# A change to a kernel

A Trainium2 kernel in Tile. Each change is traced through the code before it is run; then its result is given, and at the end why.

## The inputs

From the reference program:

~~~python
kernel_name = 'mk_adj_preln_d2_adj_512_d5d6c1'
def setup_inputs(seed: int = 0):
    np.random.seed(seed)
    _w = jnp.asarray
    def _rec_inputs():
        import jax
        import jax.numpy as jnp
        _gk = jax.random.key(seed)
        x = -0.0002928 + 1 * jax.random.normal(jax.random.fold_in(_gk, 1), (64, 256, 512), jnp.float32)
        _w = (1.0 + jnp.arange(256, dtype=jnp.float32)) ** -0.5
        _w = _w / _w.mean()
        _pij = jnp.clip(0.0625 * _w[:, None] * _w[None, :], 0.0, 1.0)
        _a = jax.random.uniform(jax.random.fold_in(_gk, 2), (256, 256)) < _pij
        _af = _a.astype(jnp.float32)
        adj = _af
        return x, adj
    x, adj = _rec_inputs()
    def _L0_gnn_setup():
        import jax, jax.numpy as jnp
        import numpy as np
        B, N, D, H = (4, 2048, 512, 8)
        HD = D // H
        key = jax.random.key(seed)
        ks = jax.random.split(key, 10)
        x = jax.random.normal(ks[0], (B, N, D), dtype=jnp.float32)
        adj = (jax.random.uniform(ks[1], (N, N)) < 0.1).astype(jnp.float32)
        s = 1.0 / np.sqrt(D)
        Wq = jax.random.normal(ks[2], (D, D), dtype=jnp.float32) * s
        Wk = jax.random.normal(ks[3], (D, D), dtype=jnp.float32) * s
        Wv = jax.random.normal(ks[4], (D, D), dtype=jnp.float32) * s
        Wo = jax.random.normal(ks[5], (D, D), dtype=jnp.float32) * s
        bq = jnp.zeros((D,), jnp.float32)
        bk = jnp.zeros((D,), jnp.float32)
        bv = jnp.zeros((D,), jnp.float32)
        bo = jnp.zeros((D,), jnp.float32)
        return {'x': x, 'adj': adj, 'Wq': Wq, 'bq': bq, 'Wk': Wk, 'bk': bk, 'Wv': Wv, 'bv': bv, 'Wo': Wo, 'bo': bo}
    _L0_gnn_all = _L0_gnn_setup()
    _L0_gnn_in = {k: v for k, v in _L0_gnn_all.items() if k in ('Wq', 'bq', 'Wk', 'bk', 'Wv', 'bv', 'Wo', 'bo', )}
    del _L0_gnn_all
    def _L1_gnn_setup():
        import jax, jax.numpy as jnp
        import numpy as np
        ALPHA = 0.2
        key = jax.random.key(seed)
        k0, k1, k2, k3 = jax.random.split(key, 4)
        B, N, C, F = (64, 1024, 512, 512)
        x = jax.random.normal(k0, (B, N, C), dtype=jnp.float32)
        W = jax.random.normal(k1, (C, F), dtype=jnp.float32) * (1.414 / np.sqrt(C + F))
        a = jax.random.normal(k2, (2 * F, 1), dtype=jnp.float32) * (1.414 / np.sqrt(2 * F + 1))
        beta = jnp.ones((1,), dtype=jnp.float32)
        mask = (jax.random.uniform(k3, (N, N)) < 0.3).astype(jnp.float32)
        return {'x': x, 'W': W, 'a': a, 'beta': beta, 'mask': mask}
    _L1_gnn_all = _L1_gnn_setup()
    _L1_gnn_in = {k: v for k, v in _L1_gnn_all.items() if k in ('W', 'a', 'beta', )}
    del _L1_gnn_all
    return {
        "x": x,
        "adj": adj,
        "L0_gnn_Wq": _L0_gnn_in["Wq"],
        "L0_gnn_bq": _L0_gnn_in["bq"],
        "L0_gnn_Wk": _L0_gnn_in["Wk"],
        "L0_gnn_bk": _L0_gnn_in["bk"],
        "L0_gnn_Wv": _L0_gnn_in["Wv"],
        "L0_gnn_bv": _L0_gnn_in["bv"],
        "L0_gnn_Wo": _L0_gnn_in["Wo"],
        "L0_gnn_bo": _L0_gnn_in["bo"],
        "L1_gnn_W": _L1_gnn_in["W"],
        "L1_gnn_a": _L1_gnn_in["a"],
        "L1_gnn_beta": _L1_gnn_in["beta"],
    }
~~~

## The kernel

This version passes the check below. Parts that the changes do not touch are left out, as marked.

~~~python
from contextlib import ExitStack
import concourse.bass as bass
import concourse.tile as tile
from concourse import mybir
from concourse.masks import make_identity
from concourse._compat import with_exitstack
F32 = mybir.dt.float32
I32 = mybir.dt.int32
AF = mybir.ActivationFunctionType
ALU = mybir.AluOpType
AX = mybir.AxisListType
ENG = mybir.EngineType
PSUM = bass.MemoryType.PSUM
P = 128
EPS = 1e-5
ALPHA = 0.2
SAFE = 1.0e30
@with_exitstack
def kernel_body(ctx: ExitStack, tc: tile.TileContext, x, adj, wq, bq, wk, bk, wv, bv, wo, bo, w, a, beta, out):
    nc = tc.nc
    B, N, D = x.shape
    H = 8
    HD = D // H
    HH = HD // 2
    NT = N // P
    DC = D // P
    QSCALE = 1.0 / 8.0
    NP = B // 2
    assert HD == 64 and N == 256 and D == 512 and B % 2 == 0
    const = ctx.enter_context(tc.tile_pool(name="const", bufs=1))
    pools = {}
    def sb(shape, tag, name, bufs=2):
        return pools["sb"].tile(shape, F32, tag=tag, name=name, bufs=bufs)
    BUFS = {"set": 13, "qk": 8, "v": 4, "pt": 4, "y": 4, "xr": 4, "e": 2, "eT": 2, "m": 2, "c": 3, "u": 4}
    def blk(tag, name):
        return sb([P, 2, N], tag, name, BUFS[tag])
    def bank(name):
        return pools["ps"].tile([P, 512], F32, tag="ps", name=name, bufs=8)
    def two(ps):
        return ps.rearrange("p (j n) -> p j n", j=2)
    main = ExitStack()
    pools["sb"] = main.enter_context(tc.tile_pool(name="sb", bufs=1))
    pools["ps"] = main.enter_context(tc.tile_pool(name="ps", bufs=1, space=PSUM))
    XT, A, QK, V, PT, PP, OT, XR, Y, H2, SC, ATT, ET = ({} for _ in range(13))
    def load(p):
        for g in (2 * p, 2 * p + 1):
            for t in range(NT):
                XT[g, t] = sb([P, D], "xt", f"x_{g}_{t}", 4)
                nc.sync.dma_start(XT[g, t], x[g, t * P:(t + 1) * P, :])
    load(0)
    ident = const.tile([P, P], F32, name="ident")
    make_identity(nc, ident)
    ones = const.tile([P, P], F32, name="ones")
    nc.gpsimd.memset(ones, 1.0)
    mhalf = const.tile([P, 2 * NT], F32, name="mhalf")
    nc.gpsimd.memset(mhalf, -0.5)
    acc = const.tile([P, N], F32, name="acc")
    nc.gpsimd.memset(acc, 0.0)
    gsums = const.tile([P, B * NT], F32, name="gsums")
# ... lines 60 to 63 left out
    def weight(name, src, permuted=False):
        raw = const.tile([P, 3, 2, N], F32, name=f"{name}_b")
        b12 = blk("set", f"{name}_b12")
        tt = const.tile([P, 4, 2, N], F32, name=f"{name}_t")
        for dst, r, f in ((raw[:, 0], 0, 0), (raw[:, 1], 1, 0), (b12, 0, 1), (raw[:, 2], 1, 1)):
            if permuted:
                for i in range(4):
                    nc.sync.dma_start(dst[i * HH:(i + 1) * HH], wo_rows(src)[r, i, :, :, f * N:(f + 1) * N])
            else:
                nc.sync.dma_start(dst, rows_in_order(src)[r, :, :, f * N:(f + 1) * N])
        b11, b21, b22 = (raw[:, i] for i in range(3))
        t1, t2, t3, t4 = (tt[:, i] for i in range(4))
        nc.vector.tensor_tensor(t1, b12, b11, ALU.subtract)
        nc.vector.tensor_tensor(t2, b22, t1, ALU.subtract)
        nc.vector.tensor_tensor(t3, b12, b22, ALU.subtract)
        nc.vector.tensor_tensor(t4, b21, t2, ALU.subtract)
        return {1: b11, 2: b21, 3: b22, 4: t4, 5: t1, 6: t2, 7: t3}, b12
    def column(name, src):
        t = const.tile([P, DC], F32, name=name)
# ... lines 83 to 85 left out
    WQ, _ = weight("wq", wq)
    WK, _ = weight("wk", wk)
    bq_sb = column("bq", bq)
    bk_sb = column("bk", bk)
    adj_sb = const.tile([P, NT, N], F32, name="adj_sb")
    nc.sync.dma_start(adj_sb, adj.rearrange("(t p) k -> p t k", p=P))
    WV, _ = weight("wv", wv)
    betai = const.tile([P, 3 * P], F32, name="betai")
    war = const.tile([P, 2, D], F32, name="war")
    maskT = const.tile([P, NT, N], F32, name="maskT")
    bo2 = const.tile([P, D], F32, name="bo2")
    def masks():
        m = blk("e", "mask")
        nc.vector.tensor_scalar(m, adj_sb, -1.0, 1.0, ALU.mult, ALU.add)
        nc.scalar.activation(m, m, AF.Exp, scale=-1.0e9)
        ps = bank("maskt")
        for k in range(NT):
            for t in range(NT):
                nc.tensor.transpose(ps[:, k * N + t * P:k * N + (t + 1) * P], m[:, t, k * P:(k + 1) * P], ident)
        nc.vector.tensor_copy(maskT, ps)
    def along(ps, cols):
        for c, col in enumerate(cols):
            nc.tensor.transpose(ps[:, c * P:(c + 1) * P], col.to_broadcast([P, P]), ident)
    def project_b():
        WO, b12 = weight("wo", wo, True)
        nc.sync.dma_start(bo2, bo.partition_broadcast(P))
        bvc = sb([P, DC], "bvc", "bvc", 1)
        with nc.allow_non_contiguous_dma(reason="a bias, once"):
            bv_v = bv.rearrange("(q i s d) -> i d q s", q=2, i=4, s=2, d=HH)
            for i in range(4):
                for q in range(2):
                    nc.sync.dma_start(bvc[i * HH:(i + 1) * HH, 2 * q:2 * q + 2], bv_v[i, :, q, :])
        ps = bank("pbo")
        for c in range(DC):
            cb = sb([P, P], "rec", f"bvb_{c}")
            nc.vector.tensor_scalar(cb, ones, bvc[:, c:c + 1], None, ALU.mult)
            for f in range(2):
                b = ((WO[1], b12), (WO[2], WO[3]))[c // 2][f]
                nc.tensor.matmul(ps[:, f * N:(f + 1) * N], cb, b[:, c % 2, :], start=(c == 0 and f == 0),
                                 stop=(c == DC - 1), skip_group_check=True)
        nc.vector.scalar_tensor_tensor(bo2, bo2, -1.0, ps, op0=ALU.add, op1=ALU.add)
        return WO
    def project_a():
        WW, b12 = weight("w", w)
        bt = sb([P, 1], "bt", "beta", 1)
        nc.sync.dma_start(bt, beta.partition_broadcast(P))
        nc.gpsimd.memset(betai, 0.0)
        nc.vector.tensor_scalar(betai[:, P:2 * P], ident, bt, None, ALU.mult)
        wa = sb([P, 2, DC, 2], "wa", "wa", 1)
        for j in range(2):
            aj = sb([P, D], "xr", f"a_{j}", BUFS["xr"])
            nc.sync.dma_start(aj, a[j * D:(j + 1) * D, 0].partition_broadcast(P))
            for c in range(DC):
                for f in range(2):
                    b = ((WW[1], b12), (WW[2], WW[3]))[c // 2][f]
                    prod = sb([P, N], "rec", f"prod_{j}_{c}_{f}")
                    nc.vector.scalar_tensor_tensor(prod, b[:, c % 2, :], 1.0, aj[:, f * N:(f + 1) * N], op0=ALU.mult,
                                                   op1=ALU.mult, accum_out=wa[:, j, c, f:f + 1])
        nc.vector.tensor_tensor(wa[:, :, :, 0], wa[:, :, :, 0], wa[:, :, :, 1], ALU.add)
        for j in range(2):
            ps = bank(f"pwa_{j}")
            along(ps, [wa[:, j, c, 0:1] for c in range(DC)])
            nc.vector.tensor_copy(war[:, j, :], ps)
        return WW
    MV = {}
    def stats(key, n, i, f, src):
        if key not in MV:
            MV[key] = (sb([P, n, 2, 6], f"st{n}", f"st_{key}"), sb([P, n, 2], f"mv{n}", f"mv_{key}"))
        nc.vector.bn_stats(MV[key][0][:, i, f, :], src)
    def scales(key, pieces):
        st, mv = MV.pop(key)
        n = mv.shape[1]
        for i in range(n):
            nc.vector.bn_aggr(mv[:, i, :], st[:, i, :pieces, :])
        rstd = sb([P, n], f"rstd{n}", f"rstd_{key}")
        mr = sb([P, n], f"mr{n}", f"mr_{key}")
        nc.gpsimd.tensor_scalar(rstd, mv[:, :, 1], EPS, 1.0, ALU.add, ALU.mult)
        nc.gpsimd.tensor_tensor(rstd, rstd, mhalf[:, :n], ALU.pow)
        nc.gpsimd.tensor_tensor(mr, mv[:, :, 0], rstd, ALU.mult)
        return rstd, mr
    def minus(mr, key):
        n = mr.shape[1]
        nmr = sb([P, n], f"nmr{n}", f"nmr_{key}")
        nc.scalar.mul(nmr, mr, -1.0)
        return nmr
    class Unit:
        def __init__(self, name, mm):
            self.name, self.mm = name, mm
        def p(self, i):
            if i in (2, 3):
                self.mm(i, self.a if i == 2 else self.b, False)
                return
            ps = bank(f"{self.name}_p{i}")
            setattr(self, {1: "a", 4: "d", 5: "b", 6: "k", 7: "k"}[i], ps)
            self.mm(i, ps, True)
            if i == 1:
                self.u2 = blk("u", f"{self.name}_u2")
                nc.scalar.copy(self.u2, two(ps))
            if i == 6:
                nc.vector.tensor_tensor(self.u2, two(ps), self.u2, ALU.add)
            if i == 7:
                self.u3 = blk("u", f"{self.name}_u3")
                nc.vector.tensor_tensor(self.u3, two(ps), self.u2, ALU.add)
    class Nothing:
        def __getattr__(self, name):
            return lambda *args: None
    def blocks(key, name):
        s = A[key] = {"name": name}
        return s
    def combine_31(s, a21, a22):
# ... lines 196 to 198 left out
        a22(s[5], ALU.add, s["a21"])
    def combine_2(s):
        s[6] = blk("set", f"s2_{s['name']}")
        nc.vector.tensor_tensor(s[6], s[5], s[1], ALU.subtract)
    def combine_4(s):
        s[3] = blk("set", f"s4_{s['name']}")
        nc.vector.tensor_tensor(s[3], s[2], s[6], ALU.subtract)
    BLOCK = (1, 2, "a21", 4)
    def x_stats(p, i):
        stats(f"x{p}", 2 * NT, i, 0, XT[2 * p + i // NT, i % NT])
    def x_normal(p, sc, i):
        xt = XT[2 * p + i // NT, i % NT]
        nc.scalar.activation(xt, xt, AF.Identity, bias=sc[1][:, i:i + 1], scale=sc[0][:, i:i + 1])
    def x_t(p):
        s = blocks(("h", p), f"h{p}")
        pss = {}
        for gi in range(2):
            g = 2 * p + gi
            for half in range(2):
                ps = pss[gi, half] = bank(f"tr_{g}_{half}")
                for c in range(2):
                    for t in range(NT):
                        f0 = (2 * half + c) * P
                        nc.tensor.transpose(ps[:, c * N + t * P:c * N + (t + 1) * P], XT[g, t][:, f0:f0 + P], ident)
                dst = blk("set", f"h_{g}_{half}")
                nc.scalar.activation(dst, two(ps), AF.Relu)
                s[BLOCK[2 * gi + half]] = dst
        def relu_of(ps):
            return lambda dst, op, other: nc.vector.scalar_tensor_tensor(dst, two(ps), 0.0, other, op0=ALU.max, op1=op)
        combine_31(s, relu_of(pss[1, 0]), relu_of(pss[1, 1]))
        for g in (2 * p, 2 * p + 1):
            for t in range(NT):
                XT.pop((g, t))
# ... lines 232 to 241 left out
        def new(self, gi, fh):
            d = 2 * fh + self.ft
            dst = QK[2 * self.pair + gi, d] = blk("qk", f"qk_{2 * self.pair + gi}_{d}")
            return dst, (bq_sb[:, d:d + 1], bk_sb[:, d:d + 1])
        def put11(self):
            dst, bias = self.new(0, 0)
            for j in range(2):
                nc.scalar.activation(dst[:, j, :], self.a[:, j * N:(j + 1) * N], AF.Identity, bias=bias[j])
# ... lines 250 to 254 left out
        def put2(self):
            self.put(1, 1, self.b, self.u3)
            self.put(1, 0, self.d, self.u3)
        def put12(self):
            self.put(0, 1, self.b, self.u2)
# ... lines 260 to 270 left out
        def new(self, gi, fh):
            dst = V[2 * self.pair + gi, fh] = blk("v", f"v_{2 * self.pair + gi}_{fh}")
            return dst
        def put11(self):
            nc.scalar.copy(self.new(0, 0), two(self.a))
        def put2(self):
            nc.vector.tensor_tensor(self.new(1, 1), two(self.b), self.u3, ALU.add)
            nc.vector.tensor_tensor(self.new(1, 0), two(self.d), self.u3, ALU.add)
        def put12(self):
            nc.vector.tensor_tensor(self.new(0, 1), two(self.b), self.u2, ALU.add)
    def scores(b, q, between=None):
        pss = [bank(f"sc_{b}_{q}_{i}") for i in range(4)]
        for pair in range(2):
            qk = QK.pop((b, 2 * q + pair))
            for k in range(NT):
                for h in range(2):
                    hs = slice(h * HD, (h + 1) * HD)
                    nc.tensor.matmul(pss[2 * pair + h][:, k * N:(k + 1) * N], qk[hs, 1, k * P:(k + 1) * P],
                                     qk[hs, 0, :], start=True, stop=True)
        for i in range(4):
            pt = PT[b, q, i] = blk("pt", f"pt_{b}_{q}_{i}")
            nc.scalar.activation(pt, two(pss[i]), AF.Exp, scale=QSCALE)
            nc.gpsimd.tensor_tensor(pt, pt, maskT, ALU.mult)
            pp = PP[b, q, i] = sb([P, N], "pp", f"pp_{b}_{q}_{i}", 4)
            nc.gpsimd.tensor_tensor(pp, pt[:, 0, :], pt[:, 1, :], ALU.add)
            if between and i in between:
                between[i]()
    def weigh(v, pts, name):
        ps = bank(f"av_{name}")
# ... lines 300 to 306 left out
    def values(b, q):
        ps = weigh(V.pop((b, q)), [PT.pop((b, q, i)) for i in range(4)], f"{b}_{q}")
        sums = bank(f"sm_{b}_{q}")
        for i in range(4):
            nc.tensor.matmul(sums[i * HH:(i + 1) * HH, :N], ones[:, :HH], PP.pop((b, q, i)), start=True, stop=True)
        rec = sb([P, N], "rec", f"rec_{b}_{q}")
        nc.vector.reciprocal(rec, sums[:, :N])
        nc.vector.tensor_tensor(acc, sums[:, :N], acc, ALU.add)
        OT[b, q] = blk("set", f"oT_{b}_{q}")
        nc.vector.tensor_tensor(OT[b, q], two(ps), rec.unsqueeze(1).to_broadcast([P, 2, N]), ALU.mult)
        return lambda: nc.gpsimd.tensor_tensor(acc, acc, rec, ALU.add)
    def o_blocks(p):
        s = blocks(("o", p), f"o{p}")
        for i, (gi, q) in zip(BLOCK, ((0, 0), (0, 1), (1, 0), (1, 1))):
            s[i] = OT.pop((2 * p + gi, q))
        def of(src):
            return lambda dst, op, other: nc.gpsimd.tensor_tensor(dst, src, other, op)
        combine_31(s, of(s["a21"]), of(s[4]))
    def residual(p, gi, fh):
        g = 2 * p + gi
        r = XR[g, fh] = blk("xr", f"xr_{g}_{fh}")
        nc.sync.dma_start(r, x[g].rearrange("(t p) c -> p t c", p=P)[:, :, fh * N:(fh + 1) * N])
        nc.gpsimd.tensor_tensor(r, r, bo2[:, fh * N:(fh + 1) * N].unsqueeze(1).to_broadcast([P, 2, N]), ALU.add)
    class UnitO(Unit):
# ... lines 331 to 333 left out
        def new(self, gi, fh):
            g = 2 * self.pair + gi
            y = Y[g, fh] = blk("y", f"y_{g}_{fh}")
            return y, XR.pop((g, fh))
        def put11(self):
            y, r = self.new(0, 0)
            nc.vector.tensor_tensor(y, two(self.a), r, ALU.add)
        def put(self, gi, fh, ps, u):
            y, r = self.new(gi, fh)
            nc.vector.tensor_tensor(y, two(ps), u, ALU.add)
            nc.vector.tensor_tensor(y, y, r, ALU.add)
        def put_in(self, gi, fh, ps, u):
            y, r = self.new(gi, fh)
            nc.vector.tensor_tensor(two(ps), two(ps), u, ALU.add)
            nc.vector.tensor_tensor(y, two(ps), r, ALU.add)
        def put2(self):
            self.put(1, 1, self.b, self.u3)
            self.put_in(1, 0, self.d, self.u3)
        def put12(self):
            self.put_in(0, 1, self.b, self.u2)
    def y_stats(g, fh):
        for t in range(NT):
            stats(f"y{g}", NT, t, fh, Y[g, fh][:, t, :])
    def normal(g, rstd, mr):
        nmr = minus(mr, f"y{g}")
        h2 = H2[g] = sb([P, NT, D], "h2", f"h2_{g}")
        SC[g] = sb([P, NT, 2], "s12", f"s12_{g}", 3)
        for t in range(NT):
            for f in range(2):
                nc.scalar.activation(h2[:, t, f * N:(f + 1) * N], Y[g, f][:, t, :], AF.Relu, bias=nmr[:, t:t + 1],
                                     scale=rstd[:, t:t + 1])
    def node_sums(g, t):
        for j in range(2):
            pr = sb([P, D], "c", f"pr_{g}_{t}_{j}", BUFS["c"])
            nc.vector.scalar_tensor_tensor(pr, H2[g][:, t, :], 1.0, war[:, j, :], op0=ALU.mult, op1=ALU.mult,
                                           accum_out=SC[g][:, t, j:j + 1])
    def gat_scores(g):
        sc = SC.pop(g)
        ps = bank(f"pe_{g}")
        along(ps, [sc[:, t, 1:2] for t in range(NT)])
        e = ATT[g] = blk("e", f"e_{g}")
        for t in range(NT):
            nc.vector.scalar_tensor_tensor(e[:, t, :], ps[:, :N], sc[:, t, 0:1], adj_sb[:, t, :], op0=ALU.add,
                                           op1=ALU.mult)
        nc.vector.scalar_tensor_tensor(e, e, ALPHA, e, op0=ALU.mult, op1=ALU.max)
    def gat_exp(g):
        for t in range(NT):
            i = NT * g + t
            nc.scalar.activation(ATT[g][:, t, :], ATT[g][:, t, :], AF.Exp, accum_out=gsums[:, i:i + 1])
    def gat_divide(e, sums, name):
        rec = sb([P, NT], "grec", f"grec_{name}", 3)
        nc.vector.reciprocal(rec, sums)
        for t in range(NT):
            nc.vector.scalar_tensor_tensor(e[:, t, :], e[:, t, :], rec[:, t:t + 1],
                                           betai[:, (1 - t) * P:(3 - t) * P], op0=ALU.mult, op1=ALU.add)
    def gat_t(g):
        e = ATT.pop(g)
        ET[g] = blk("eT", f"eT_{g}")
        ps = bank(f"at_{g}")
        for k in range(NT):
            for t in range(NT):
                nc.tensor.transpose(ps[:, k * N + t * P:k * N + (t + 1) * P], e[:, t, k * P:(k + 1) * P], ident)
        nc.scalar.copy(ET[g], two(ps))
    def gat_z(p):
        s = blocks(("z", p), f"z{p}")
        pss = {}
        for gi in range(2):
            g = 2 * p + gi
            h2, eT = H2.pop(g), ET.pop(g)
            for half in range(2):
                ps = pss[gi, half] = bank(f"pz_{g}_{half}")
                for f in range(2):
                    fs = slice((2 * half + f) * P, (2 * half + f + 1) * P)
                    for k in range(NT):
                        nc.tensor.matmul(ps[:, f * N:(f + 1) * N], h2[:, k, fs], eT[:, k, :],
                                         start=(k == 0), stop=(k == NT - 1))
                dst = blk("set", f"z_{g}_{half}")
                nc.scalar.copy(dst, two(ps))
                s[BLOCK[2 * gi + half]] = dst
        def of(ps):
            return lambda dst, op, other: nc.vector.tensor_tensor(dst, two(ps), other, op)
        combine_31(s, of(pss[1, 0]), of(pss[1, 1]))
    class UnitW(Unit):
        def __init__(self, p):
            self.pair, self.o = p, {}
            super().__init__(f"w_{p}", nodes_mm(A.pop(("z", p)), WW))
        def elu(self, gi, fh, src, o=None):
            g = 2 * self.pair + gi
            m = blk("m", f"m_{g}_{fh}")
            nc.scalar.activation(m, src, AF.Relu, scale=-1.0)
            nc.scalar.activation(m, m, AF.Exp, scale=-1.0)
            o = o or blk("c", f"o_{g}_{fh}")
            nc.vector.scalar_tensor_tensor(o, src, 0.0, Y.pop((g, fh)), op0=ALU.max, op1=ALU.add)
            self.o[gi, fh] = (o, m)
        def finish(self, gi, fh, eng):
            g = 2 * self.pair + gi
            o, m = self.o[gi, fh]
            eng.tensor_tensor(o, o, m, ALU.add)
            nc.sync.dma_start(out[g].rearrange("(t p) c -> p t c", p=P)[:, :, fh * N:(fh + 1) * N], o)
        def put11(self):
            self.elu(0, 0, two(self.a))
        def put2(self):
            c = blk("c", f"o_{2 * self.pair + 1}_1")
            nc.vector.tensor_tensor(c, two(self.b), self.u3, ALU.add)
            nc.vector.tensor_tensor(two(self.d), two(self.d), self.u3, ALU.add)
            self.elu(1, 1, c, c)
            self.elu(1, 0, two(self.d))
        def put12(self):
            nc.vector.tensor_tensor(two(self.b), two(self.b), self.u2, ALU.add)
            self.elu(0, 1, two(self.b))
    def whole(u):
        for i in (1, 4, 6, 2):
            u.p(i)
        u.put11()
        u.p(7)
        u.p(5)
        u.put2()
    with tc.manual_schedule(engines={ENG.PE}):
        for i in range(2 * NT):
            x_stats(0, i)
        sc = scales("x0", 1)
        sc = sc[0], minus(sc[1], "x0")
        for i in range(2 * NT):
            x_normal(0, sc, i)
        x_t(0)
        s = A["h", 0]
        combine_2(s)
        combine_4(s)
        load(1)
        ua, ub, uv = UnitQK(0, 0), UnitQK(0, 1), UnitV(0)
        whole(ua)
        ub.p(1)
        ua.p(3)
        ua.put12()
        for i in (4, 6, 2):
            ub.p(i)
        ub.put11()
        ub.p(7)
        ub.p(5)
        ub.put2()
        masks()
        ub.p(3)
        ub.put12()
        scores(0, 0)
        whole(uv)
        WO = project_b()
        uv.p(3)
        uv.put12()
        A.pop(("h", 0))
        WW = None
        with tc.manual_schedule(engines={ENG.DVE, ENG.Activation, ENG.Pool}):
            nothing = Nothing()
            for p in range(NP + 2):
                now, nxt, prev, last = p < NP, p + 1 < NP, 0 <= p - 1 < NP, 0 <= p - 2 < NP
                g0, g1 = 2 * p, 2 * p + 1
                b0, b1 = g0 - 2, g1 - 2
                add = None
                if now and p > 0:
                    scores(g0, 0)
                uw = UnitW(p - 2) if last else nothing
                uw.p(1)
                if nxt:
                    x_stats(p + 1, 0)
                    x_stats(p + 1, 1)
                uw.p(4)
                if nxt:
                    x_stats(p + 1, 2)
                    x_stats(p + 1, 3)
                uw.p(6)
                uw.p(2)
                uw.put11()
                uw.p(7)
                uw.p(5)
                uw.put2()
                uw.finish(0, 0, nc.gpsimd)
                if nxt:
                    xsc = scales(f"x{p + 1}", 1)
                if prev:
                    o_blocks(p - 1)
                if now:
                    add = values(g0, 0)
                    scores(g0, 1, {1: add})
                if p == 0:
                    WW = project_a()
                uw.p(3)
                if prev:
                    combine_2(A["o", p - 1])
                if nxt:
                    xsc = xsc[0], minus(xsc[1], f"x{p + 1}")
                    x_normal(p + 1, xsc, 0)
                    x_normal(p + 1, xsc, 1)
                uo = UnitO(p - 1) if prev else nothing
                uo.p(1)
                uw.finish(1, 1, nc.vector)
                uw.put12()
                uw.finish(1, 0, nc.vector)
                if nxt:
                    x_normal(p + 1, xsc, 2)
                    x_normal(p + 1, xsc, 3)
                uo.p(4)
                if prev:
                    combine_4(A["o", p - 1])
                uo.p(6)
                uw.finish(0, 1, nc.vector)
                uo.p(2)
                uo.put11()
                if nxt:
                    x_t(p + 1)
                if p + 2 < NP:
                    load(p + 2)
                uo.p(7)
                if nxt:
                    combine_2(A["h", p + 1])
                if prev:
                    y_stats(b0, 0)
                uo.p(5)
                uo.put2()
                A.pop(("o", p - 1), None)
                if now:
                    add = values(g0, 1)
                def scales_1():
                    add()
                    if prev:
                        S1[0] = scales(f"y{b1}", 2)
                def scales_0():
                    if prev:
                        S1[1] = scales(f"y{b0}", 2)
                S1 = {}
                if prev:
                    y_stats(b1, 1)
                    y_stats(b1, 0)
                if nxt:
                    combine_4(A["h", p + 1])
                uo.p(3)
                uo.put12()
                if prev:
                    y_stats(b0, 1)
                if now:
                    scores(g1, 0, {1: scales_1, 3: scales_0})
                elif prev:
                    S1[0] = scales(f"y{b1}", 2)
                    S1[1] = scales(f"y{b0}", 2)
                ua, ub, uv = (UnitQK(p + 1, 0), UnitQK(p + 1, 1), UnitV(p + 1)) if nxt else (nothing,) * 3
                ua.p(1)
                ua.p(4)
                if prev:
                    normal(b1, *S1[0])
                ua.p(6)
                if prev:
                    node_sums(b1, 0)
                    node_sums(b1, 1)
                ua.p(2)
                ua.put11()
                if prev:
                    normal(b0, *S1[1])
                ua.p(7)
                if prev:
                    node_sums(b0, 0)
                ua.p(5)
                ua.put2()
                if now:
                    add = values(g1, 0)
                    scores(g1, 1, {1: add})
                if prev:
                    node_sums(b0, 1)
                ua.p(3)
                ua.put12()
                ub.p(1)
                if prev:
                    gat_scores(b1)
                    gat_scores(b0)
                ub.p(4)
                if prev:
                    gat_exp(b1)
                    gat_exp(b0)
                ub.p(6)
                ub.p(2)
                ub.put11()
                ub.p(7)
                if prev:
                    for g in (b1, b0):
                        gat_divide(ATT[g], gsums[:, NT * g:NT * (g + 1)], g)
                ub.p(5)
                ub.put2()
                if now:
                    values(g1, 1)()
                uv.p(1)
                if prev:
                    gat_t(b1)
                    gat_t(b0)
                ub.p(3)
                ub.put12()
                uv.p(4)
                uv.p(6)
                uv.p(2)
                uv.put11()
                if now:
                    for gi, fh in ((0, 0), (1, 1), (1, 0), (0, 1)):
                        residual(p, gi, fh)
                uv.p(7)
                uv.p(5)
                uv.put2()
                if prev:
                    gat_z(p - 1)
                uv.p(3)
                uv.put12()
                if prev:
                    combine_2(A["z", p - 1])
                    combine_4(A["z", p - 1])
                A.pop(("h", p + 1), None)
    def shifted_scores(g):
        gat_scores(g)
        e = ATT[g]
        nmax = sb([P, NT], "gmax", f"gmax_{g}", 3)
        ssum = sb([P, NT], "gsum", f"gsum_{g}", 3)
        nc.vector.tensor_reduce(nmax, e, AX.X, ALU.max, negate=True)
        for t in range(NT):
            nc.scalar.activation(e[:, t, :], e[:, t, :], AF.Exp, bias=nmax[:, t:t + 1],
                                 accum_out=ssum[:, t:t + 1])
        gat_divide(e, ssum, g)
# ... lines 654 to 656 left out
        ok = sb([P, N], "rec", f"ok_{j}")
# ... lines 658 to 660 left out
    ps = bank("count")
    nc.tensor.matmul(ps[:1, :3], ones[:, :1], bad, start=True, stop=True)
    count = const.tile([1, 1], F32, name="count_f")
    nc.vector.tensor_reduce(count, ps[:1, :3], AX.X, ALU.add)
    flag = const.tile([1, 1], I32, name="flag")
    nc.vector.tensor_copy(flag, count)
    main.close()
    def general(src, dst, W, mask):
# ... lines 669 to 673 left out
        rstd, mr = scales("fx", 1)
        nmr = minus(mr, "fx")
# ... lines 676 to 683 left out
        qk = []
# ... lines 685 to 735 left out
        for f in range(2):
            y_stats("f", f)
        normal("f", *scales("yf", 2))
# ... lines 739 to 763 left out
    with tc.If(again > 0):
        with ExitStack() as st:
            pools["sb"] = st.enter_context(tc.tile_pool(name="fsb", bufs=1))
            pools["ps"] = st.enter_context(tc.tile_pool(name="fps", bufs=1, space=PSUM))
            W = []
# ... lines 769 to 783 left out
_INS = ['x', 'adj', 'L0_gnn_Wq', 'L0_gnn_bq', 'L0_gnn_Wk', 'L0_gnn_bk', 'L0_gnn_Wv', 'L0_gnn_bv',
        'L0_gnn_Wo', 'L0_gnn_bo', 'L1_gnn_W', 'L1_gnn_a', 'L1_gnn_beta']
_OUTS = [((64, 256, 512), 'float32')]
def kernel(**inputs):
# ... lines 788 to 793 left out
    arrays, args = {}, []
    for name in _INS:
        a = _np.ascontiguousarray(inputs[name])
        arrays[f"in_{name}_dram"] = a
        args.append(nc.dram_tensor(f"in_{name}_dram", a.shape, _mybir.dt.from_np(a.dtype), kind="ExternalInput").ap())
    for i, (shape, dtype) in enumerate(_OUTS):
        dt = _mybir.dt.from_np(_np.dtype(dtype))
        args.append(nc.dram_tensor(f"out_{i}_dram", shape, dt, kind="ExternalOutput").ap())
# ... lines 802 to 807 left out
~~~

## The check

Each version is built for the chip and then run in the instruction-level simulator with its race detector on. The run must end, and the outputs must be finite and agree with the reference within bounds. A version can fail by a data race, a semaphore race, a deadlock, NaN or inf, wrong values, a read of memory that it has not written, or a refusal by the build. The simulator fills memory that was never written with NaN and refuses most reads of bytes that still belong to an earlier tile. Tile gives a tile its slot at its first write; tiles of one tag take their slots in the order in which the code first writes them, while other ready work may be reordered; a deadlock over slots is found when the kernel is built.

## Change 1, to the kernel above

~~~diff
--- before.py
+++ after.py
@@ -26,7 +26,7 @@
     DC = D // P
     QSCALE = 1.0 / 8.0
     NP = B // 2
-    assert HD == 64 and N == 256 and D == 512 and B % 2 == 0
+    assert HD == 64 and N == 256 and D == 512 and B % 2 == 0 and NP > 4
     const = ctx.enter_context(tc.tile_pool(name="const", bufs=1))
     pools = {}
     def sb(shape, tag, name, bufs=2):
@@ -126,27 +126,34 @@
         nc.vector.scalar_tensor_tensor(bo2, bo2, -1.0, ps, op0=ALU.add, op1=ALU.add)
         return WO
     def project_a():
-        WW, b12 = weight("w", w)
+        blocks_w, b12 = weight("w", w)
+        WW.update(blocks_w)
         bt = sb([P, 1], "bt", "beta", 1)
         nc.sync.dma_start(bt, beta.partition_broadcast(P))
-        nc.gpsimd.memset(betai, 0.0)
-        nc.vector.tensor_scalar(betai[:, P:2 * P], ident, bt, None, ALU.mult)
         wa = sb([P, 2, DC, 2], "wa", "wa", 1)
+        aj = []
         for j in range(2):
-            aj = sb([P, D], "xr", f"a_{j}", BUFS["xr"])
-            nc.sync.dma_start(aj, a[j * D:(j + 1) * D, 0].partition_broadcast(P))
-            for c in range(DC):
-                for f in range(2):
-                    b = ((WW[1], b12), (WW[2], WW[3]))[c // 2][f]
-                    prod = sb([P, N], "rec", f"prod_{j}_{c}_{f}")
-                    nc.vector.scalar_tensor_tensor(prod, b[:, c % 2, :], 1.0, aj[:, f * N:(f + 1) * N], op0=ALU.mult,
-                                                   op1=ALU.mult, accum_out=wa[:, j, c, f:f + 1])
-        nc.vector.tensor_tensor(wa[:, :, :, 0], wa[:, :, :, 0], wa[:, :, :, 1], ALU.add)
-        for j in range(2):
-            ps = bank(f"pwa_{j}")
-            along(ps, [wa[:, j, c, 0:1] for c in range(DC)])
-            nc.vector.tensor_copy(war[:, j, :], ps)
-        return WW
+            aj.append(sb([P, D], "xr", f"a_{j}", BUFS["xr"]))
+            nc.sync.dma_start(aj[j], a[j * D:(j + 1) * D, 0].partition_broadcast(P))
+        def part(n):
+            if n < 4:
+                j = n // 2
+                for c in (2 * (n % 2), 2 * (n % 2) + 1):
+                    for f in range(2):
+                        b = ((WW[1], b12), (WW[2], WW[3]))[c // 2][f]
+                        prod = sb([P, N], "rec", f"prod_{j}_{c}_{f}")
+                        nc.vector.scalar_tensor_tensor(prod, b[:, c % 2, :], 1.0, aj[j][:, f * N:(f + 1) * N],
+                                                       op0=ALU.mult, op1=ALU.mult, accum_out=wa[:, j, c, f:f + 1])
+            elif n == 4:
+                nc.vector.tensor_tensor(wa[:, :, :, 0], wa[:, :, :, 0], wa[:, :, :, 1], ALU.add)
+                nc.gpsimd.memset(betai, 0.0)
+                nc.vector.tensor_scalar(betai[:, P:2 * P], ident, bt, None, ALU.mult)
+            else:
+                for j in range(2):
+                    ps = bank(f"pwa_{j}")
+                    along(ps, [wa[:, j, c, 0:1] for c in range(DC)])
+                    nc.vector.tensor_copy(war[:, j, :], ps)
+        return part
     MV = {}
     def stats(key, n, i, f, src):
         if key not in MV:
@@ -186,9 +193,6 @@
             if i == 7:
                 self.u3 = blk("u", f"{self.name}_u3")
                 nc.vector.tensor_tensor(self.u3, two(ps), self.u2, ALU.add)
-    class Nothing:
-        def __getattr__(self, name):
-            return lambda *args: None
     def blocks(key, name):
         s = A[key] = {"name": name}
         return s
@@ -333,7 +337,7 @@
             super().__init__(f"o_{p}", nodes_mm(A["o", p], WO))
         def new(self, gi, fh):
             g = 2 * self.pair + gi
-            y = Y[g, fh] = blk("y", f"y_{g}_{fh}")
+            y = Y[g, fh] = blk("qk" if self.pair == NP - 2 else "y", f"y_{g}_{fh}")
             return y, XR.pop((g, fh))
         def put11(self):
             y, r = self.new(0, 0)
@@ -351,11 +355,10 @@
             self.put_in(1, 0, self.d, self.u3)
         def put12(self):
             self.put_in(0, 1, self.b, self.u2)
-    def y_stats(g, fh):
-        for t in range(NT):
-            stats(f"y{g}", NT, t, fh, Y[g, fh][:, t, :])
-    def normal(g, rstd, mr):
-        nmr = minus(mr, f"y{g}")
+    def y_stats(key, n, i, g, fh):
+        for t in range(NT):
+            stats(f"y{key}", n, i + t, fh, Y[g, fh][:, t, :])
+    def normal(g, rstd, nmr):
         h2 = H2[g] = sb([P, NT, D], "h2", f"h2_{g}")
         SC[g] = sb([P, NT, 2], "s12", f"s12_{g}", 3)
         for t in range(NT):
@@ -441,206 +444,364 @@
         def put12(self):
             nc.vector.tensor_tensor(two(self.b), two(self.b), self.u2, ALU.add)
             self.elu(0, 1, two(self.b))
-    def whole(u):
-        for i in (1, 4, 6, 2):
+    def products(u, *which):
+        for i in which:
             u.p(i)
-        u.put11()
-        u.p(7)
-        u.p(5)
-        u.put2()
-    with tc.manual_schedule(engines={ENG.PE}):
+            if i == 2:
+                u.put11()
+            if i == 5:
+                u.put2()
+            if i == 3:
+                u.put12()
+    SCALE = {}
+    def x_scales(p):
+        SCALE["x", p] = scales(f"x{p}", 1)
+    def x_normals(p, *which):
+        if 0 in which:
+            rstd, mr = SCALE["x", p]
+            SCALE["x", p] = rstd, minus(mr, f"x{p}")
+        for i in which:
+            x_normal(p, SCALE["x", p], i)
+    def y_stats_0(p):
+        y_stats(p, 2 * NT, 0, 2 * p, 0)
+    def y_stats_1(p):
+        y_stats(p, 2 * NT, NT, 2 * p + 1, 1)
+        y_stats(p, 2 * NT, NT, 2 * p + 1, 0)
+    def y_stats_2(p):
+        y_stats(p, 2 * NT, 0, 2 * p, 1)
+    def y_scales(p):
+        SCALE["y", p] = scales(f"y{p}", 2)
+    def y_normal(p, gi):
+        if gi == 1:
+            rstd, mr = SCALE["y", p]
+            SCALE["y", p] = rstd, minus(mr, f"y{p}")
+        normal(2 * p + gi, *(c[:, NT * gi:NT * (gi + 1)] for c in SCALE["y", p]))
+    def y_sums(p, gi, *which):
+        for t in which:
+            node_sums(2 * p + gi, t)
+    def divide(p):
+        for g in (2 * p + 1, 2 * p):
+            gat_divide(ATT[g], gsums[:, NT * g:NT * (g + 1)], g)
+    def residuals(p):
+        for gi, fh in ((0, 0), (1, 1), (1, 0), (0, 1)):
+            residual(p, gi, fh)
+    def combine_24(s):
+        combine_2(s)
+        combine_4(s)
+    def start():
         for i in range(2 * NT):
             x_stats(0, i)
-        sc = scales("x0", 1)
-        sc = sc[0], minus(sc[1], "x0")
-        for i in range(2 * NT):
-            x_normal(0, sc, i)
+        x_scales(0)
+        x_normals(0, *range(2 * NT))
         x_t(0)
-        s = A["h", 0]
-        combine_2(s)
-        combine_4(s)
+        combine_24(A["h", 0])
         load(1)
         ua, ub, uv = UnitQK(0, 0), UnitQK(0, 1), UnitV(0)
-        whole(ua)
+        products(ua, 1, 4, 6, 2, 7, 5)
         ub.p(1)
-        ua.p(3)
-        ua.put12()
-        for i in (4, 6, 2):
-            ub.p(i)
-        ub.put11()
-        ub.p(7)
-        ub.p(5)
-        ub.put2()
+        products(ua, 3)
+        products(ub, 4, 6, 2, 7, 5)
         masks()
-        ub.p(3)
-        ub.put12()
+        products(ub, 3)
         scores(0, 0)
-        whole(uv)
-        WO = project_b()
-        uv.p(3)
-        uv.put12()
-        A.pop(("h", 0))
-        WW = None
+        products(uv, 1, 4, 6, 2, 7, 5)
+        wo_blocks = project_b()
+        products(uv, 3)
+        return wo_blocks
+    def first():
+        for i in range(2 * NT):
+            x_stats(1, i)
+        x_scales(1)
+        add = values(0, 0)
+        scores(0, 1, {1: add})
+        x_normals(1, *range(2 * NT))
+        x_t(1)
+        load(2)
+        s = A["h", 1]
+        ua, ub, uv = UnitQK(1, 0), UnitQK(1, 1), UnitV(1)
+        ua.p(1)
+        combine_24(s)
+        products(ua, 4, 6)
+        prods = project_a()
+        prods(0)
+        products(ua, 2, 7)
+        add = values(0, 1)
+        prods(1)
+        scores(1, 0, {1: add})
+        products(ua, 5)
+        ub.p(1)
+        prods(2)
+        products(ub, 4)
+        products(ua, 3)
+        products(ub, 6, 2)
+        prods(3)
+        add = values(1, 0)
+        scores(1, 1, {1: add})
+        products(ub, 7, 5)
+        uv.p(1)
+        products(ub, 3)
+        prods(4)
+        products(uv, 4)
+        for i in range(2 * NT):
+            x_stats(2, i)
+        values(1, 1)()
+        o_blocks(0)
+        x_scales(2)
+        products(uv, 6)
+        combine_2(A["o", 0])
+        products(uv, 2)
+        x_normals(2, *range(2 * NT))
+        products(uv, 7)
+        combine_4(A["o", 0])
+        products(uv, 5)
+        residuals(0)
+        prods(5)
+        return uv
+    def second(uv):
+        p = 1
+        scores(2, 0)
+        products(uv, 3)
+        uo = UnitO(0)
+        products(uo, 1, 4, 6, 2)
+        x_t(2)
+        load(3)
+        products(uo, 7)
+        combine_2(A["h", 2])
+        y_stats_0(0)
+        products(uo, 5)
+        add = values(2, 0)
+        y_stats_1(0)
+        combine_4(A["h", 2])
+        ua, ub, uv = UnitQK(2, 0), UnitQK(2, 1), UnitV(2)
+        products(uo, 3)
+        y_stats_2(0)
+        scores(2, 1, {1: lambda: (add(), y_scales(0))})
+        ua.p(1)
+        products(ua, 4)
+        y_normal(0, 1)
+        products(ua, 6, 2)
+        y_normal(0, 0)
+        products(ua, 7)
+        y_sums(0, 1, 0, 1)
+        add = values(2, 1)
+        scores(3, 0, {1: add})
+        products(ua, 5)
+        ub.p(1)
+        y_sums(0, 0, 0)
+        products(ub, 4)
+        products(ua, 3)
+        products(ub, 6, 2)
+        y_sums(0, 0, 1)
+        add = values(3, 0)
+        scores(3, 1, {1: add})
+        gat_scores(1)
+        gat_scores(0)
+        products(ub, 7)
+        gat_exp(1)
+        gat_exp(0)
+        products(ub, 5)
+        uv.p(1)
+        products(ub, 3)
+        divide(0)
+        products(uv, 4)
+        gat_t(1)
+        gat_t(0)
+        values(3, 1)()
+        products(uv, 6, 2)
+        residuals(1)
+        products(uv, 7, 5)
+        gat_z(0)
+        products(uv, 3)
+        combine_24(A["z", 0])
+    def round(p, v):
+        g0, g1 = 2 * p, 2 * p + 1
+        scores(g0, 0)
+        uw = UnitW(p - 2)
+        uw.p(1)
+        x_stats(p + 1, 0)
+        x_stats(p + 1, 1)
+        uw.p(4)
+        x_stats(p + 1, 2)
+        x_stats(p + 1, 3)
+        products(uw, 6, 2, 7, 5)
+        uw.finish(0, 0, nc.gpsimd)
+        x_scales(p + 1)
+        o_blocks(p - 1)
+        add = values(g0, 0)
+        scores(g0, 1, {1: add})
+        uw.p(3)
+        combine_2(A["o", p - 1])
+        x_normals(p + 1, 0, 1)
+        uo = UnitO(p - 1)
+        uo.p(1)
+        uw.finish(1, 1, nc.vector)
+        uw.put12()
+        uw.finish(1, 0, nc.vector)
+        x_normals(p + 1, 2, 3)
+        uo.p(4)
+        combine_4(A["o", p - 1])
+        uo.p(6)
+        uw.finish(0, 1, nc.vector)
+        products(uo, 2)
+        x_t(p + 1)
+        if p + 2 < NP:
+            load(p + 2)
+        uo.p(7)
+        combine_2(A["h", p + 1])
+        y_stats_0(p - 1)
+        products(uo, 5)
+        add = values(g0, 1)
+        y_stats_1(p - 1)
+        combine_4(A["h", p + 1])
+        products(uo, 3)
+        y_stats_2(p - 1)
+        scores(g1, 0, {1: lambda: (add(), y_scales(p - 1))})
+        ua, ub = UnitQK(p + 1, 0), UnitQK(p + 1, 1)
+        products(ua, 1, 4)
+        y_normal(p - 1, 1)
+        products(ua, 6)
+        y_sums(p - 1, 1, 0, 1)
+        products(ua, 2)
+        y_normal(p - 1, 0)
+        products(ua, 7, 5)
+        y_sums(p - 1, 0, 0)
+        add = values(g1, 0)
+        scores(g1, 1, {1: add})
+        products(ua, 3)
+        y_sums(p - 1, 0, 1)
+        products(ub, 1)
+        gat_scores(g1 - 2)
+        products(ub, 4)
+        gat_exp(g1 - 2)
+        gat_scores(g0 - 2)
+        products(ub, 6)
+        gat_exp(g0 - 2)
+        products(ub, 2, 7)
+        divide(p - 1)
+        products(ub, 5)
+        if not v:
+            gat_t(g1 - 2)
+            gat_t(g0 - 2)
+        values(g1, 1)()
+        uv = UnitV(p + 1)
+        if v:
+            uv.p(1)
+            gat_t(g1 - 2)
+            gat_t(g0 - 2)
+        products(ub, 3)
+        if v:
+            products(uv, 4, 6, 2)
+        residuals(p)
+        if v:
+            products(uv, 7, 5)
+        gat_z(p - 1)
+        if v:
+            products(uv, 3)
+        combine_24(A["z", p - 1])
+        return uv
+    def last(uv):
+        p = NP - 1
+        g0, g1 = 2 * p, 2 * p + 1
+        scores(g0, 0)
+        products(uv, 1, 4, 6, 2, 7)
+        o_blocks(p - 1)
+        products(uv, 5)
+        add = values(g0, 0)
+        combine_24(A["o", p - 1])
+        scores(g0, 1, {1: add})
+        products(uv, 3)
+        uo = UnitO(p - 1)
+        products(uo, 1, 4, 6, 2, 7)
+        add = values(g0, 1)
+        y_stats_0(p - 1)
+        scores(g1, 0, {1: add})
+        products(uo, 5)
+        y_stats_1(p - 1)
+        uw = UnitW(p - 2)
+        products(uw, 1, 4)
+        products(uo, 3)
+        y_stats_2(p - 1)
+        products(uw, 6)
+        add = values(g1, 0)
+        y_scales(p - 1)
+        scores(g1, 1, {1: add})
+        y_normal(p - 1, 1)
+        products(uw, 2)
+        y_sums(p - 1, 1, 0, 1)
+        y_normal(p - 1, 0)
+        products(uw, 7, 5)
+        uw.finish(0, 0, nc.gpsimd)
+        y_sums(p - 1, 0, 0, 1)
+        gat_scores(g1 - 2)
+        gat_scores(g0 - 2)
+        uw.finish(1, 1, nc.vector)
+        gat_exp(g1 - 2)
+        gat_exp(g0 - 2)
+        uw.finish(1, 0, nc.vector)
+        values(g1, 1)()
+        divide(p - 1)
+        products(uw, 3)
+        o_blocks(p)
+        gat_t(g1 - 2)
+        gat_t(g0 - 2)
+        uw.finish(0, 1, nc.vector)
+        residuals(p)
+        combine_2(A["o", p])
+        gat_z(p - 1)
+        combine_4(A["o", p])
+    def end():
+        p = NP - 1
+        g0, g1 = 2 * p, 2 * p + 1
+        uo = UnitO(p)
+        products(uo, 1, 4)
+        combine_24(A["z", p - 1])
+        products(uo, 6, 2, 7)
+        y_stats_0(p)
+        products(uo, 5)
+        y_stats_1(p)
+        uw = UnitW(p - 1)
+        products(uw, 1, 4)
+        products(uo, 3)
+        y_stats_2(p)
+        y_scales(p)
+        y_normal(p, 1)
+        y_normal(p, 0)
+        products(uw, 6, 2)
+        y_sums(p, 1, 0, 1)
+        y_sums(p, 0, 0, 1)
+        products(uw, 7)
+        gat_scores(g1)
+        gat_exp(g1)
+        products(uw, 5)
+        uw.finish(0, 0, nc.gpsimd)
+        gat_scores(g0)
+        gat_exp(g0)
+        divide(p)
+        uw.finish(1, 1, nc.gpsimd)
+        uw.finish(1, 0, nc.gpsimd)
+        gat_t(g1)
+        products(uw, 3)
+        gat_t(g0)
+        gat_z(p)
+        uw.finish(0, 1, nc.gpsimd)
+        combine_24(A["z", p])
+        uw = UnitW(p)
+        products(uw, 1, 4, 6, 2, 7, 5)
+        uw.finish(0, 0, nc.gpsimd)
+        products(uw, 3)
+        uw.finish(1, 1, nc.vector)
+        uw.finish(1, 0, nc.gpsimd)
+        uw.finish(0, 1, nc.vector)
+    with tc.manual_schedule(engines={ENG.PE}):
+        WO = start()
+        WW = {}
         with tc.manual_schedule(engines={ENG.DVE, ENG.Activation, ENG.Pool}):
-            nothing = Nothing()
-            for p in range(NP + 2):
-                now, nxt, prev, last = p < NP, p + 1 < NP, 0 <= p - 1 < NP, 0 <= p - 2 < NP
-                g0, g1 = 2 * p, 2 * p + 1
-                b0, b1 = g0 - 2, g1 - 2
-                add = None
-                if now and p > 0:
-                    scores(g0, 0)
-                uw = UnitW(p - 2) if last else nothing
-                uw.p(1)
-                if nxt:
-                    x_stats(p + 1, 0)
-                    x_stats(p + 1, 1)
-                uw.p(4)
-                if nxt:
-                    x_stats(p + 1, 2)
-                    x_stats(p + 1, 3)
-                uw.p(6)
-                uw.p(2)
-                uw.put11()
-                uw.p(7)
-                uw.p(5)
-                uw.put2()
-                uw.finish(0, 0, nc.gpsimd)
-                if nxt:
-                    xsc = scales(f"x{p + 1}", 1)
-                if prev:
-                    o_blocks(p - 1)
-                if now:
-                    add = values(g0, 0)
-                    scores(g0, 1, {1: add})
-                if p == 0:
-                    WW = project_a()
-                uw.p(3)
-                if prev:
-                    combine_2(A["o", p - 1])
-                if nxt:
-                    xsc = xsc[0], minus(xsc[1], f"x{p + 1}")
-                    x_normal(p + 1, xsc, 0)
-                    x_normal(p + 1, xsc, 1)
-                uo = UnitO(p - 1) if prev else nothing
-                uo.p(1)
-                uw.finish(1, 1, nc.vector)
-                uw.put12()
-                uw.finish(1, 0, nc.vector)
-                if nxt:
-                    x_normal(p + 1, xsc, 2)
-                    x_normal(p + 1, xsc, 3)
-                uo.p(4)
-                if prev:
-                    combine_4(A["o", p - 1])
-                uo.p(6)
-                uw.finish(0, 1, nc.vector)
-                uo.p(2)
-                uo.put11()
-                if nxt:
-                    x_t(p + 1)
-                if p + 2 < NP:
-                    load(p + 2)
-                uo.p(7)
-                if nxt:
-                    combine_2(A["h", p + 1])
-                if prev:
-                    y_stats(b0, 0)
-                uo.p(5)
-                uo.put2()
-                A.pop(("o", p - 1), None)
-                if now:
-                    add = values(g0, 1)
-                def scales_1():
-                    add()
-                    if prev:
-                        S1[0] = scales(f"y{b1}", 2)
-                def scales_0():
-                    if prev:
-                        S1[1] = scales(f"y{b0}", 2)
-                S1 = {}
-                if prev:
-                    y_stats(b1, 1)
-                    y_stats(b1, 0)
-                if nxt:
-                    combine_4(A["h", p + 1])
-                uo.p(3)
-                uo.put12()
-                if prev:
-                    y_stats(b0, 1)
-                if now:
-                    scores(g1, 0, {1: scales_1, 3: scales_0})
-                elif prev:
-                    S1[0] = scales(f"y{b1}", 2)
-                    S1[1] = scales(f"y{b0}", 2)
-                ua, ub, uv = (UnitQK(p + 1, 0), UnitQK(p + 1, 1), UnitV(p + 1)) if nxt else (nothing,) * 3
-                ua.p(1)
-                ua.p(4)
-                if prev:
-                    normal(b1, *S1[0])
-                ua.p(6)
-                if prev:
-                    node_sums(b1, 0)
-                    node_sums(b1, 1)
-                ua.p(2)
-                ua.put11()
-                if prev:
-                    normal(b0, *S1[1])
-                ua.p(7)
-                if prev:
-                    node_sums(b0, 0)
-                ua.p(5)
-                ua.put2()
-                if now:
-                    add = values(g1, 0)
-                    scores(g1, 1, {1: add})
-                if prev:
-                    node_sums(b0, 1)
-                ua.p(3)
-                ua.put12()
-                ub.p(1)
-                if prev:
-                    gat_scores(b1)
-                    gat_scores(b0)
-                ub.p(4)
-                if prev:
-                    gat_exp(b1)
-                    gat_exp(b0)
-                ub.p(6)
-                ub.p(2)
-                ub.put11()
-                ub.p(7)
-                if prev:
-                    for g in (b1, b0):
-                        gat_divide(ATT[g], gsums[:, NT * g:NT * (g + 1)], g)
-                ub.p(5)
-                ub.put2()
-                if now:
-                    values(g1, 1)()
-                uv.p(1)
-                if prev:
-                    gat_t(b1)
-                    gat_t(b0)
-                ub.p(3)
-                ub.put12()
-                uv.p(4)
-                uv.p(6)
-                uv.p(2)
-                uv.put11()
-                if now:
-                    for gi, fh in ((0, 0), (1, 1), (1, 0), (0, 1)):
-                        residual(p, gi, fh)
-                uv.p(7)
-                uv.p(5)
-                uv.put2()
-                if prev:
-                    gat_z(p - 1)
-                uv.p(3)
-                uv.put12()
-                if prev:
-                    combine_2(A["z", p - 1])
-                    combine_4(A["z", p - 1])
-                A.pop(("h", p + 1), None)
+            uv = first()
+            second(uv)
+            for p in range(2, NP - 1):
+                uv = round(p, p < NP - 2)
+            last(uv)
+            end()
     def shifted_scores(g):
         gat_scores(g)
         e = ATT[g]
@@ -734,8 +895,9 @@
                                      start=(c == 0), stop=(c == DC - 1))
                 nc.vector.tensor_tensor(Y["f", f][:, t, :], ps[:, :N], xt[:, t, f * N:(f + 1) * N], ALU.add)
         for f in range(2):
-            y_stats("f", f)
-        normal("f", *scales("yf", 2))
+            y_stats("f", NT, 0, "f", f)
+        rstd, mr = scales("yf", 2)
+        normal("f", rstd, minus(mr, "fy"))
         for t in range(NT):
             node_sums("f", t)
         shifted_scores("f")
~~~

### Trace

1. Hunks, in order.
 - The assert adds `NP > 4`. B=64 gives NP=32.
 - `project_a` is split into `part(0..5)`. It touches tags `xr`, `rec`, `bt`, `wa`, and `betai`, `war`, `WW`.
 - `Nothing` is removed.
 - Y of pair NP-2 moves from tag `y` to tag `qk`.
 - The statistics and scales of y are now kept for a whole pair, so tags `st4`, `mv4`, `rstd4`, `mr4`, `nmr4` are shared with x.
 - The loop becomes `start`, `first`, `second`, `round`, `last`, `end`. This reorders use of `set`, `qk`, `v`, `u`, `m`, `c`, `ps`.
 - The fallback calls `y_stats("f", NT, 0, "f", f)` and `minus(mr, "fy")`.

2. Coverage with NP=32; `round` runs p=2..30.
 - `load`: 0, 1, 2, 3, then p+2 = 4..31.
 - x chain: 0, 1, 2, then p+1 = 3..31.
 - UnitO: 0 in `second`, 1..29 in `round`, 30 in `last`, 31 in `end`.
 - UnitW: 0..28, 29 in `last`, 30 and 31 in `end`.
 - `gat_z`: 0, 1..29, 30, 31. Residuals: 0, 1, 2..30, 31.
 No pair is skipped or done twice.

3. New names. `WW = {}` is bound before `first()`, and `WW.update(blocks_w)` fills it before any UnitW. `WO = start()` binds the outer name that UnitO uses. `betai` is zeroed on Pool and its middle written in `prods(4)`, before `divide(0)`. `war` is written in `prods(5)`, before `y_sums(0, ...)`. All eight (j, c) products precede `prods(4)`: n=0,1 cover j=0 and n=2,3 cover j=1. Operands are as before, so they stay legal.

4. Pair statistics. `y_stats_0` and `y_stats_2` fill indices 0,1; `y_stats_1` fills 2,3 with f=1 then f=0. Both pieces of all four exist before `y_scales`. `mhalf` is `[P, 2 * NT]`, so n=4 fits. `y_normal(p, 1)` always comes first and stores the negated `mr` (mean times rstd); `y_normal(p, 0)` takes columns 0:2. The fallback negates explicitly. Tag `rstd4` with 2 slots holds at most x's and y's, and x's is finished before the next `x_scales`.

5. Tag `qk`, 8 slots. In `last` all 8 hold pair 31. `scores(g0,0)` and `scores(g0,1)` free 4 before `uo.put11`. Then put11 gives 5, `scores(g1,0)` gives 3, put2 gives 5, put12 gives 6. Would strict slot rotation matter, since the second-oldest tile (g1, d=2) lives until `scores(g1,1)`? The old loop wrote `ua.put2()` before `scores(g1, 1)` with that same tile live, and it built. By the Tile page, slots are allocated from a free pool. Pair 31 then uses `y`, whose pair 29 tiles are popped by UnitW(29) in `last`. In `first` the count goes 6, 4, 5, 3, 5, 6, 7, 5, 7, 8: within 8.

6. Tags `v`, `u`, `xr`, `rec`. V of the next pair is first written after `values(g1,1)` in every phase. In `last`, put11 precedes `values(g0,0)` and put12 precedes `values(g0,1)`. Tag `u` peaks at 4. The two `aj` tiles die at `prods(1)` and `prods(3)`, before `residuals(0)`. A live `rec` during `prods(1)` leaves one slot to cycle; its reader `add` runs on Pool and needs no prod tile.

7. Tag `set`, 13 slots, ordinary rounds. A unit set holds 7 tiles once `a21` is dead, if the left-out part of `combine_31` makes s[5] and s[7] in this tag. `round` begins at 4 OT + 7 z = 11, falls to 5, peaks near 11 after `values(g1,1)`, and ends at 11. `first` and `second` also peak at 11.

8. Round p=30 passes `v` false. UnitV(31) is not run before `gat_z(29)`, so 7 h + 4 OT = 11 are live and six z writes follow, plus `combine_24`. Code order gives more than 13. Is this a deadlock? The copies for `z_58_0` and `z_58_1` take slots 12 and 13, and the third blocks ScalarE. TensorE has its own queue and still holds `scores(62,0)` and `uv.p(1)`, `uv.p(4)`. Banks: 2 unread pz + 4 scores + a + d = 8, exactly what exists. Those two products are the last readers of h1 and h4, so two slots free and both copies land.

9. Following on: the exps then free score banks and `uv.p(6)` runs, freeing h6. `uv.p(2)` adds into a and frees h2. These serve z7 and z5. Then `a21` dies for z6, and `uv.p(7)` frees h7 for z3. Nothing TensorE needs here sits behind the blocked VectorE writes: the k tiles of products 6 and 7 take two separate free banks.

10. Next in `last`, `o_blocks(30)` on Pool: live are h5, h3, 4 OT, 7 z = 13. `uv.p(5)` frees h5 for one tile. The second waits for `uv.p(3)`, behind `values(62,0)` and `scores(62,1)`. Their inputs are V(62,0), `ones`, the QK tiles (62,2) and (62,3), and pt and pp tiles whose Pool work precedes `o_blocks`. The VectorE write of OT may block and hold av, leaving b + av + 4 scores, under 8 banks. `uv.p(3)` runs, the pair closes, and `a21` frees a slot for OT. Then o6 waits; `uo.p(1)` and `uo.p(4)` run without it, o4 is released, `combine_2` runs, o1 is released, and `combine_4` runs. No cycle.

11. Does manual order permit one engine to pass another's blocked slot? In the old loop tag `m` had 2 slots, yet put11 plus put2 wrote three m tiles before `uw.finish(0, 0, nc.gpsimd)`. That build relied on Pool serving a blocked ScalarE, so order is kept per engine.

12. Tags `m` and `c` in the tail. In `end`, the final `products(uw, 3)` writes o on VectorE without reading m; its c slot comes from `finish(0,0)`. Its m slot comes from `finish(1,0)` on Pool, which waits only for an older m and o. In `last`, each `pr` tile has a slot once `finish(0,0)` has stored. `e`, `eT`, `h2` hold two each and are popped before reuse.

13. Banks elsewhere: the `last` stretch holds uw.a, uw.d and four score banks, plus av and sm, at most 8, and VectorE drains the last two without a later product. `UnitQK(1, 0)` is made before s[6] exists; `nodes_mm` is left out. The old UnitO was likewise made before s[3], so a lookup at `p(i)` is consistent with the printed use.

14. Weighing: no missing write, wrong index or illegal operand appears. The riskiest new access is the third z copy of `gat_z(29)` with `set` full; it is closed by `products(uv, 1, 4, 6, 2, 7)` in `last`, which TensorE reaches within 8 banks. A slot deadlock there is the main remaining risk. The forecast is a pass.

Verdict before the run: it passes the check (chance of passing: 77 in 100).

### Result

The version passed the check. It also gave the right result on a Trainium2 chip.

## Why change 1 passed

A near version deadlocked:

~~~text
DeadlockException: Deadlock detected!
Tile xr_62_0_22732 (needed by I-22733, InstDMACopy from kernel.py::332) is waiting for a slot of tag 'xr' of pool 'sb' (bufs=4); all of that tag's slots are held by xr_60_0_22179, xr_60_1_22188, xr_61_0_22185, xr_61_1_22182.
Tile y_60_0_22395 (needed by I-22396, InstTensorTensor from kernel.py::344) is waiting for a slot of tag 'y' of pool 'sb' (bufs=4); all of that tag's slots are held by y_58_0_21779, y_58_1_21874, y_59_0_21834, y_59_1_21831.
If the tiles on a line above must be live at the same time, raise bufs= for their tag or give some of them another tag.
  line 964, in kernel: with _tile.TileContext(nc) as tc:
~~~

From that version to this one:

~~~diff
--- before.py
+++ after.py
@@ -338,5 +338,5 @@
         def new(self, gi, fh):
             g = 2 * self.pair + gi
-            y = Y[g, fh] = blk("y", f"y_{g}_{fh}")
+            y = Y[g, fh] = blk("qk" if self.pair == NP - 2 else "y", f"y_{g}_{fh}")
             return y, XR.pop((g, fh))
         def put11(self):
~~~

The tightest new place is `last`. There `products(uo, 1, 4, 6, 2, 7)` reaches `put11` of UnitO(30), which writes y_60_0 on VectorE. This comes before UnitW(29) exists, and only its `elu` pops and last reads Y of pair 29. VectorE is under `manual_schedule`, so the write cannot be moved behind those reads.

With every pair in tag `y` (4 slots), y_60_0 waits for slots held by y_58_0, y_58_1, y_59_0 and y_59_1. Their release stands later on the same engine. The near version's message names exactly that tile and those holders. Its xr line likely follows: xr_62_0 waits for the four xr tiles of pair 30, whose readers are the stuck `put` calls.

`blk("qk" if self.pair == NP - 2 else "y", ...)` breaks the cycle. No UnitQK follows pair 31, so `qk` only drains. Its 8 tiles fall to 4 after `scores(g0, 1)`, then go 5, 3, 5, 6 as Y is written around `scores(g1, 0)`.

In `round`, `uw.put12()` precedes `products(uo, 2)`, so 4 `y` slots are enough there. Pair 31 writes `y` in `end`, after UnitW(29) has finished.

The deciding rule comes from the message and the code: a tile waits for a free slot of its tag, and an ordered engine cannot pass that wait.

The trace in hindsight. The forecast was right. Step 5 decided it: it counted `qk` through `last` (8, 4, 5, 3, 5, 6) and saw that pair 31 meets a `y` tag already emptied by UnitW(29). It did not say that tag `y` alone would deadlock, and step 14 ranked `set` as the main risk.

Step 6 is false in "Tag `u` peaks at 4". In written order no second unit is open between any unit's product 7 and its `put2`, so at most 2 are live; the conclusion stands.

Steps 7 to 10 rest partly on the left-out `combine_31`, and step 13 on `nodes_mm`. The build and pass settle the doubts over `set` at p=30, the 8 banks and the `m` and `c` waits. They do not confirm each intermediate count.

To carry over. When a hand-ordered pipeline moves a producer of a new pair ahead of the last reader of an older pair, count that tag's live tiles in the new order on each ordered engine. If another tag is borrowed, count its remaining tiles at each new first write.
